# A change to a kernel

A Trainium2 kernel in raw Bass. Each change is traced through the code before it is run; then its result is given, and at the end why.

## The inputs

From the reference program:

~~~python
kernel_name = 'mk_seq_preln_d2_jaxref_r8_1abd85'
~~~

The reference program's inputs, by name, type and shape:

~~~text
L0_attn_z: float32 [2, 1024, 128]
L0_attn_wq: float32 [128, 64]
L0_attn_wk: float32 [128, 64]
L0_attn_wv: float32 [128, 64]
L0_attn_fcq_w: float32 [64, 1024]
L0_attn_fcq_b: float32 [1024]
L0_attn_fck_w: float32 [64, 1024]
L0_attn_fck_b: float32 [1024]
L0_attn_fcv_w: float32 [64, 1024]
L0_attn_fcv_b: float32 [1024]
L0_attn_fco_w: float32 [1024, 128]
L0_attn_fco_b: float32 [128]
L0_ffn_router_w: float32 [8, 128]
L0_ffn_up_proj: float32 [8, 128, 256]
L0_ffn_down_proj: float32 [8, 128, 128]
L1_attn_W_kv_down: float32 [128, 128]
L1_attn_W_k_up: float32 [128, 128]
L1_attn_W_v_up: float32 [128, 128]
L1_attn_W_q: float32 [128, 128]
L1_attn_W_q_rope: float32 [128, 32]
L1_attn_W_k_rope: float32 [128, 32]
L1_attn_W_o: float32 [128, 128]
L1_ffn_Wr1: float32 [128, 32]
L1_ffn_br1: float32 [32]
L1_ffn_Wr2: float32 [32, 8]
L1_ffn_br2: float32 [8]
L1_ffn_Ws1: float32 [128, 512]
L1_ffn_bs1: float32 [512]
L1_ffn_Ws2: float32 [512, 128]
L1_ffn_bs2: float32 [128]
L1_ffn_We1: float32 [8, 128, 512]
L1_ffn_be1: float32 [8, 512]
L1_ffn_We2: float32 [8, 512, 128]
L1_ffn_be2: float32 [8, 128]
~~~

## The kernel

This version passes the check below. Parts that the changes do not touch are left out, as marked.

~~~python
import numpy as np
from contextlib import ExitStack
import concourse.bass as bass
from concourse import mybir
F32 = mybir.dt.float32
F32R = mybir.dt.float32r
U32 = mybir.dt.uint32
ACT = mybir.ActivationFunctionType
ALU = mybir.AluOpType
AX = mybir.AxisListType
ds, ts = bass.ds, bass.ts
P = 128
E = 128
B, T = 2, 1024
N = B * T
NT = N // P
TT = T // P
BLK = 512
# ... lines 19 to 36 left out
        ins = nc.vector.bn_stats(m.stats[:, t, :], m.x[:, t, :])
# ... lines 38 to 40 left out
        ins = nc.vector.bn_aggr(m.mv[:, t, :], m.stats[:, t, :])
# ... lines 42 to 53 left out
        ins = nc.vector.tensor_scalar(m.xn[:, j % 2, t, :], m.x[:, at, :], m.mv[:, at, 0:1], m.rstd[:, at:at + 1],
                                      ALU.subtract, ALU.mult)
# ... lines 56 to 61 left out
        ins = nc.tensor.transpose(tr[j % 2][:, ts(t, P)], m.xn[:, j % 2, t, :], m.ident[:, :])
# ... lines 63 to 69 left out
def l0_prologue(nc, m, d):
    with ExitStack() as ctx:
        def sb(name, shape, dt=F32):
            return ctx.enter_context(nc.sbuf_tensor(name, shape, dt))
        def pb(name, shape):
            return ctx.enter_context(nc.psum_tensor(name, shape, F32))
# ... lines 76 to 96 left out
        def sem(name):
            return m.ctx.enter_context(nc.semaphore(name))
# ... lines 99 to 262 left out
def step_script(n):
    has = step_units(n + 1 < STEPS0, n > 0)
    out = []
    for kt in range(TT):
        for at, part in enumerate((("ST", kt, 0), ("ST", kt, 1), ("PV", kt - 1, 0), ("PV", kt - 1, 1))):
            if part[0] == "ST" or kt or n:
                out.append(part)
            out += [("UNIT",) + u for u in GAPS.get((kt, at), []) if u in has]
# ... lines 271 to 283 left out
def l0_attention(nc, m, d):
    with ExitStack() as ctx:
        def sb(name, shape, dt=F32):
            return ctx.enter_context(nc.sbuf_tensor(name, shape, dt))
        def sem(name):
            return m.ctx.enter_context(nc.semaphore(name))
        R2 = range(2)
        qq = [[sb(f"qq{a}{h}", [P, T], F32R) for h in R2] for a in R2]
        q2 = [[sb(f"q2_{a}{h}", [P, T], F32R) for h in R2] for a in R2]
        prob = [sb(f"prob{s}", [P, 2, T]) for s in range(4)]
        psum_k = [sb(f"psum_k{a}", [P, 2, T]) for a in R2]
# ... lines 295 to 305 left out
        st = [ctx.enter_context(nc.psum_tensor(f"st{h}", [P, BLK], F32)) for h in R2]
        pv = ctx.enter_context(nc.psum_tensor("pv", [P, T], F32))
        work = [ctx.enter_context(nc.psum_tensor(f"work{h}", [P, 2, BLK], F32)) for h in R2]
# ... lines 309 to 312 left out
        st_filled, exp_done, pv_done, ut_ready = sem("st_filled"), sem("exp_done"), sem("pv_done"), sem("ut_ready")
# ... lines 314 to 318 left out
        def _(sp):
# ... lines 320 to 324 left out
            def rows(k, u):
                sp.wait_ge(read, u + 1)
                for h in R2:
# ... lines 328 to 332 left out
            def sums(k, u):
# ... lines 334 to 340 left out
                for hh in R2:
# ... lines 342 to 358 left out
        def _(pool):
            for a in R2:
                for h in R2:
# ... lines 362 to 369 left out
            for n in range(STEPS0):
                total = psum_k[n % 2]
                for kt in range(1, TT):
                    for h in R2:
                        pool.wait_ge(exp_done, 4 * TT * n + 4 * kt + 2 + h + 1)
                        if kt == 1:
                            if h == 0 and n >= 2:
                                pool.wait_ge(filled, place(n - 1, ("l", 0)) + 1)
                            nc.gpsimd.tensor_tensor(total[:, h, :], prob[0][:, h, :], prob[1][:, h, :],
                                                    ALU.add).then_inc(summed, 1)
                        else:
                            pool.wait_ge(summed, per * n + 2 * (kt - 2) + h + 1)
                            nc.gpsimd.tensor_tensor(total[:, h, :], total[:, h, :], prob[kt % 4][:, h, :],
                                                    ALU.add).then_inc(summed, 1)
        @block.scalar
        def _(act):
            def project(k, j, u):
                act.wait_ge(filled, u + 1)
                for h in R2:
# ... lines 389 to 396 left out
            for u, (kind, x) in enumerate(in_psum(FIRST_UNITS)):
                if kind == "q":
                    project(0, x, u)
            for n in range(STEPS0):
                for what, *rest in step_script(n):
# ... lines 402 to 404 left out
                    elif what == "PV":
# ... lines 406 to 408 left out
                    else:
                        kt, j = rest
                        for h in R2:
# ... lines 412 to 415 left out
                            elif n:
                                act.wait_ge(pv_done, 2 * TT * (n - 1) + 2 * (kt + 4) + j + 1)
                                act.wait_ge(summed, 14 * (n - 1) + 2 * (kt + 3) + h + 1)
                            nc.scalar.activation(prob[kt % 4][:, h, ts(j, BLK)], st[h][:, :], ACT.Exp,
                                                 scale=D0 ** -0.5).then_inc(exp_done, 1)
            for j in R2:
                keep_product(STEPS0 - 1, j)
        @block.vector
        def _(v):
            def unit(kind, x, u, k):
                buf = work[u % 2]
                if kind == "q":
                    cols = ts(x, BLK)
                    for h in R2:
                        head = 2 * (k % PAIRS) + h
                        v.wait_ge(hi_done, 4 * k + 2 * x + h + 1)
                        ins = nc.vector.scalar_tensor_tensor(q2[k % 2][h][D0:P, cols], buf[D0:P, h, :],
# ... lines 433 to 435 left out
                elif kind == "s":
                    v.wait_ge(filled, u + 1)
                    nc.vector.reduce_max(mx[:, x % 2, :, x // 2], buf[:, :, :], AX.X).then_inc(read, 1)
# ... lines 439 to 442 left out
                elif kind == "m":
                    v.wait_ge(row_loaded, 80 * k + 16)
                    v.wait_ge(filled, u + 1)
                    nc.vector.scalar_tensor_tensor(mrow[:, :], buf[0:2 * TT, 0, 0:P], -1.0, tcol[:, :],
                                                   ALU.mult, ALU.subtract).then_inc(read, 1)
                elif kind == "l":
                    v.wait_ge(filled, u + 1)
                    nc.vector.tensor_copy(rsum[:, :], buf[:, 0, :]).then_inc(read, 1)
                elif kind == "r":
                    v.wait_ge(sums_moved, 64 * k + 16)
                    nc.vector.reciprocal(inv_c[:, :], sums_c[:, :]).then_inc(inv_ready, 1)
                elif kind == "n":
# ... lines 455 to 457 left out
                else:
                    v.wait_ge(filled, u + 1)
                    out = m.out_t[:, ds(batch(k), T)]
                    nc.vector.tensor_tensor(out, buf[:, :, :].rearrange("p a n -> p (a n)"), out, ALU.add
                                            ).then_inc(read, 1)
            def run(units, base, done, ahead):
                seen = 0
                for kind, x in units:
                    unit(kind, x, base + seen, done if kind in "lrng" else ahead)
# ... lines 467 to 473 left out
        def _(pe):
            def unit(kind, x, u, k):
                buf = work[u % 2]
                if u >= 2:
                    pe.wait_ge(read, u - 1)
                if kind == "q":
                    cols = ds(batch(k) + BLK * x, BLK)
                    for h in R2:
                        head = 2 * (k % PAIRS) + h
                        for part in R2:
                            ins = nc.tensor.matmul(buf[:, h, :],
                                                   m.w_all[:, head, part, :, :].rearrange("p a c -> p (a c)"),
                                                   m.aq[:, cols], start=(part == 0), stop=(part == 1))
                elif kind == "s":
# ... lines 488 to 491 left out
                    nc.tensor.matmul(buf[:, 0, :], qq[k % 2][0][0:D0, ts(t, P)], m.ak[0:D0, keys],
                                     start=True, stop=True)
                    ins = nc.tensor.matmul(buf[:, 1, :], qq[k % 2][1][D0:P, ts(t, P)], m.kb[D0:P, keys],
                                           start=True, stop=True)
                elif kind == "m":
                    pe.wait_ge(mmax_ready, k + 1)
                    ins = nc.tensor.matmul(buf[0:2 * TT, 0, 0:P], mmax[:, :, :].rearrange("p h t -> p (h t)"),
                                           m.ident[:, :], start=True, stop=True)
                elif kind == "l":
                    pe.wait_ge(summed, 14 * (k + 1))
                    for q in range(4):
                        ins = nc.tensor.matmul(buf[32 * q:32 * (q + 1), 0, :], ones[:, :],
                                               psum_k[k % 2][:, q // 2, ts(q % 2, BLK)], start=True, stop=True)
                else:
                    pe.wait_ge(norm_done, k + 1)
                    for j in R2:
                        ins = nc.tensor.matmul(buf[:, j, :], m.g_all[:, k % PAIRS, :], on[:, ts(j, BLK)],
                                               start=True, stop=True)
                ins.then_inc(filled, 1)
            def product(s, kt, j):
                pe.wait_ge(exp_done, 4 * TT * s + 4 * kt + 2 * j + 2)
                if kt == 0 and s:
                    pe.wait_ge(ut_ready, 2 * (s - 1) + j + 1)
                for h in R2:
                    ins = nc.tensor.matmul(pv[D0 * h:D0 * (h + 1), ts(j, BLK)], m.c_all[:, TT * (s // PAIRS) + kt, :],
                                           prob[kt % 4][:, h, ts(j, BLK)],
# ... lines 518 to 520 left out
            for u, (kind, x) in enumerate(in_psum(FIRST_UNITS)):
                unit(kind, x, u, 0)
            for n in range(STEPS0):
                for what, *rest in step_script(n):
# ... lines 525 to 528 left out
                    elif what == "PV":
                        kt, j = rest
                        product(n if kt >= 0 else n - 1, kt % TT, j)
                    else:
# ... lines 533 to 536 left out
                        for h in R2:
                            at = 4 * TT * n + 4 * kt + 2 * j + h
                            if at >= 2:
                                pe.wait_ge(exp_done, at - 1)
# ... lines 541 to 544 left out
            for j in R2:
# ... lines 546 to 549 left out
def residual_out(nc, m, d):
    with ExitStack() as ctx:
        ob = ctx.enter_context(nc.sbuf_tensor("ob", [P, BLK], F32))
        tr = ctx.enter_context(nc.psum_tensor("trr", [P, TPB, P], F32))
        def sem(name):
            return m.ctx.enter_context(nc.semaphore(name))
# ... lines 556 to 587 left out
def split_chunks(m):
    width = 9 * P
    out = []
    for arrays in m.split:
        flat = [a[:, :, :].rearrange("p u d -> p (u d)") for a in arrays]
        size = flat[0].shape[1]
        for at in range(0, size, width):
            out.append([a[:, at:min(at + width, size)] for a in flat])
# ... lines 596 to 600 left out
def router(nc, m, d, layer, w_dram, w1_dram, b1_dram, b2_dram):
    L = str(layer)
    with ExitStack() as ctx:
        def sb(name, shape, dt=F32):
            return ctx.enter_context(nc.sbuf_tensor(name + "_r" + L, shape, dt))
        def sem(name):
            return m.ctx.enter_context(nc.semaphore(name + "_r" + L))
# ... lines 608 to 627 left out
        step, shifted, exp_done, gate_ready = sem("step"), sem("shifted"), sem("exp_done"), sem("gate_ready")
        x_split, w_lead, experts_loaded = sem("x_split"), sem("w_lead"), sem("experts_loaded")
        sources = m.split
        m.split = [(sb(f"whole{n}", lead.shape), lead, rest) for n, (_, lead, rest) in enumerate(sources)]
# ... lines 632 to 637 left out
        def _(sp):
# ... lines 639 to 643 left out
            for (whole, _, _), (src, _, _) in zip(m.split, sources):
# ... lines 645 to 663 left out
        def _(v):
# ... lines 665 to 688 left out
            v.wait_ge(exp_done, 1)
# ... lines 690 to 705 left out
            else:
                nc.vector.tensor_tensor(col[:, 3, :], top[:, :, 1], top[:, :, 0], ALU.subtract).then_inc(shifted, 1)
                v.wait_ge(exp_done, 2)
# ... lines 709 to 724 left out
        def _(act):
# ... lines 726 to 741 left out
            nc.scalar.activation(ex[:, :, :], lg[:, :, :], ACT.Exp).then_inc(exp_done, 1)
            if layer == 1:
                act.wait_ge(shifted, 2)
                nc.scalar.activation(col[:, 7, :], col[:, 3, :], ACT.Exp, scale=1.0 / TOPK).then_inc(exp_done, 1)
# ... lines 746 to 769 left out
def experts0(nc, m, d):
    with ExitStack() as ctx:
        def sb(name, shape, dt=F32):
            return ctx.enter_context(nc.sbuf_tensor(name, shape, dt))
        def pb(name, shape):
            return ctx.enter_context(nc.psum_tensor(name, shape, F32))
        def sem(name):
            return m.ctx.enter_context(nc.semaphore(name))
# ... lines 778 to 863 left out
def l1_prologue(nc, m, d):
    with ExitStack() as ctx:
        def sb(name, shape, dt=F32):
            return ctx.enter_context(nc.sbuf_tensor(name, shape, dt))
        def pb(name, shape):
            return ctx.enter_context(nc.psum_tensor(name, shape, F32))
        def sem(name):
            return m.ctx.enter_context(nc.semaphore(name))
# ... lines 872 to 945 left out
                nc.scalar.copy(m.xt_all[:, ts(j, BLK)], tr[j % 2][:, :]).then_inc(xt_ready, 1)
            copy_xt(0)
            act.wait_ge(loaded, 16 * 8)
            for j in range(NBLK):
                if j + 1 < NBLK:
                    copy_xt(j + 1)
                act.wait_ge(ck_filled, j + 1)
                nc.scalar.copy(m.ck_all[:, ts(j, BLK)], ckp[:, :]).then_inc(ck_ready, 1)
                for u in (2 * j, 2 * j + 1):
                    act.wait_ge(rot_step, u + 1)
                    if u >= 2:
                        act.wait_ge(packed, u - 1)
                    c = 2 + 2 * rotary[u % 2][2]
                    nc.scalar.activation(low[u % 2][:, :], rot[u % 2][:, :], ACT.Copy, scale=m.coef[:, c:c + 1])
                    nc.scalar.copy(hi[u % 2][:, :], rot[u % 2][:, :]).then_inc(hi_ready, 1)
        @block.tensor
        def _(pe):
            transpose_block(nc, pe, m, 0, tr, xn_ready, xt_ready, transposed)
            pe.wait_ge(loaded, 16 * 8)
            for j in range(NBLK):
                if j + 1 < NBLK:
                    transpose_block(nc, pe, m, j + 1, tr, xn_ready, xt_ready, transposed)
                pe.wait_ge(xt_ready, j + 1)
                if j:
                    pe.wait_ge(ck_ready, j)
                nc.tensor.matmul(ckp[:, :], wkv[:, :], m.xt_all[:, ts(j, BLK)], start=True, stop=True
                                 ).then_inc(ck_filled, 1)
                for u in (2 * j, 2 * j + 1):
                    if u % 2:
                        pe.wait_ge(ck_ready, j + 1)
                        if j:
                            pe.wait_ge(v_read, j)
                        for t in range(TPB):
                            ins = nc.tensor.matmul(vp[:, t, :], m.ck_all[:, ts(TPB * j + t, P)], wv[:, :],
                                                   start=True, stop=True)
                        ins.then_inc(v_filled, 1)
                    if u >= 2:
                        pe.wait_ge(r_read, u - 1)
                    src, _, n = rotary[u % 2]
                    for s in range(2):
                        ins = nc.tensor.matmul(rp[u % 2][s][:, :], wrope[:, 2 * n + s, :], src[:, ts(j, BLK)],
                                               start=True, stop=True)
                    ins.then_inc(r_filled, 1)
def q_pieces(kt):
    lo = P * kt
    return [(lo, BLK), (BLK, T)] if lo < BLK else [(lo, T)]
def s_width(t):
    return (t + 1) * P
def streams1():
    scores = [("ST", n, kt, g) for n in range(STEPS1) for kt in range(TT) for g in range(4)]
    values = [("PV", n, kt, x) for n in range(STEPS1) for kt in range(TT) for x in range(len(q_pieces(kt)))]
    maxima = []
    for k in range(STEPS1):
        maxima += [("e", k, t, x) for t in range(TPB) for x in range(2)]
        for x in range(2):
            maxima += [("s", k, t, 2 * x + h) for h in range(2) for t in range(TPB, TT)] + [("m", k, x)]
    projections = [(kind, k, j) for k in range(STEPS1) for j in range(2) for kind in "kq"]
    return [scores, values, maxima, projections, [("t", k) for k in range(STEPS1)]]
def pass_time(width):
    return max(0.2, 0.24 * width / BLK)
def pe_time(item):
    kind = item[0]
    if kind == "ST":
        return sum(pass_time(hi - lo) for lo, hi in q_pieces(item[2]))
    if kind == "PV":
        lo, hi = q_pieces(item[2])[item[3]]
        return 0.15 + 0.95 * (hi - lo) / BLK
    if kind == "e":
        return 2 * pass_time(s_width(item[2]))
    if kind == "s":
        return pass_time(BLK) + pass_time(s_width(item[2]) - BLK)
    return {"k": 1.0, "q": 1.0, "m": 0.2, "t": 0.9}[kind]
def read_time(item):
    kind = item[0]
    if kind == "ST":
        return 0.17 + 0.85 * (T - P * item[2]) / T
    if kind in "es":
        return (2 if kind == "e" else 1) * (0.16 + s_width(item[2]) / 960)
    return {"k": 1.4, "q": 1.4, "m": 0.3, "t": 0.8, "PV": 0.0}[kind]
def banks_of(item):
# ... lines 1026 to 1031 stand in the diff
def plan1():
    queues = [list(s) for s in streams1()]
    order, place, before = [], {}, {}
    free, holder = [0.0] * BANKS, [None] * BANKS
    done, clock = {}, {"PE": 0.0, "ACT": 0.0, "DVE": 0.0, "POOL": 0.0}
    def ready(item):
        kind, n = item[0], item[1]
        if kind == "ST":
            back = TT * n + item[2] - 2
            need = [("row", n, item[3] // 2)]
            need += [("PV", back // TT, back % TT, len(q_pieces(back % TT)) - 1)] * (back >= 0)
        elif kind == "PV":
            need = [("masked", n, item[2])] + [("ut", n - 1)] * (n > 0)
        elif kind in "es":
            half = int(kind == "s")
            need = [("loaded", 4 * n + 2 * half + 1)] + [("freed", n - 2, half)] * (n >= 2)
        elif kind == "m":
            need = [("s", n, TT - 1, 2 * item[2] + h) for h in range(2)]
        elif kind == "t":
            need = [("ut", n)]
        else:
            at = 4 * n + 2 * item[2] + (kind == "q")
            need = [("ST", n - 2, 0, 3)] * (n >= 2) + [("head", at - 2)] * (at >= 2)
        return max([done[x] + TURN for x in need], default=0.0) if all(x in done for x in need) else None
    def choose(item):
        want = banks_of(item)
        sets = [(b,) for b in range(BANKS)] if want == 1 else [(b, b + 1) for b in range(0, BANKS, 2)] if want else [()]
        return min(sets, key=lambda s: (max([free[b] for b in s], default=0.0), -free[s[0] ^ 1] if want == 1 else 0))
    while any(queues):
        found = []
        for q in queues:
            at = ready(q[0]) if q else None
            if at is not None:
                banks = choose(q[0])
# ... lines 1066 to 1073 stand in the diff
        order.append(item)
        place[item] = banks[0] if banks else None
        before[item] = sorted({holder[b] for b in banks if holder[b] is not None})
        end = clock["PE"] = start + pe_time(item)
        if kind == "PV":
            done[item] = end
            if item[2] == TT - 1:
                clock["ACT"] = max(clock["ACT"], end + TURN, done.get(("t", n - 1), 0.0)) + 1.05
                done[("ut", n)] = clock["ACT"]
            continue
        eng = "ACT" if kind in ("ST", "k", "q") else "DVE"
        clock[eng] = max(clock[eng], end + TURN) + read_time(item)
        done[item] = clock[eng]
        for b in banks:
            free[b], holder[b] = clock[eng] + TURN, item
        if kind in "kq":
            maker = "POOL" if n else "DVE"
# ... lines 1091 to 1098 stand in the diff
            done[("row", n, item[2])] = clock["DVE"] + 2.4
    return order, place, before
ROPE_FILLS = [k for k in range(STEPS1) if k % QUADS < 2]
def rope_fills(k):
    return len([f for f in ROPE_FILLS if f <= k])
def l1_attention(nc, m, d):
    with ExitStack() as ctx:
        def sb(name, shape, dt=F32):
            return ctx.enter_context(nc.sbuf_tensor(name, shape, dt))
        def sem(name):
            return m.ctx.enter_context(nc.semaphore(name))
        R2, R4 = range(2), range(4)
        HEAD = 3 * DR
        ROW = HEAD + 3 * D1
        kk = [sb(f"l1_kk{a}", [P, 4, T], F32R) for a in R2]
        qq = [sb(f"l1_qq{a}", [P, 4, T], F32R) for a in R2]
        prob = [sb(f"l1_prob{s}", [P, 4, T]) for s in R2]
        low = [sb(f"l1_low{i}", [P, BLK]) for i in R2]
        hi = [sb(f"l1_hi{i}", [P, BLK], F32R) for i in R2]
        signed = sb("l1_signed", [P, BLK])
        head = [sb(f"l1_head{s}", [P, T], F32R) for s in R2]
        ut = sb("l1_ut", [P, T])
        mx = sb("l1_mx", [P, 4, TT])
        mrow = [sb(f"l1_mrow{pair}", [2 * TT, P], F32R) for pair in R2]
        rs = sb("l1_rs", [P, TT, 4])
        pv = ctx.enter_context(nc.psum_tensor("l1_pv", [P, T], F32))
        banks = [ctx.enter_context(nc.psum_tensor(f"l1_banks{i}", [P, T], F32)) for i in range(BANKS // 2)]
        order, place, before = plan1()
        read_units = [item for item in order if item[0] in "esmt"]
        unit_at = {item: i for i, item in enumerate(read_units)}
        order_at = {item: i for i, item in enumerate(order)}
        cleared, rope_copied, pv_cleared = sem("cleared1"), sem("rope_copied"), sem("pv_cleared1")
        rope_loaded, heads_loaded = ([sem(f"{name}_loaded1{j}") for j in R2] for name in ("rope", "heads"))
        row_loaded = [sem(f"row_loaded1{x}") for x in R2]
        filled, read = sem("work_filled1"), sem("work_read1")
        projected, halves, headed = sem("projected"), sem("halves"), sem("headed")
        rs_ready, signed_done = sem("rs_ready"), sem("signed_done")
        masked = sem("masked")
        st_filled, exp_done, pv_done, ut_ready = sem("st_filled1"), sem("exp_done1"), sem("pv_done1"), sem("ut_ready1")
        block = ctx.enter_context(nc.Block())
        def batch(k):
            return T * (k // QUADS)
# ... lines 1141 to 1146 stand in the diff
            return 4 * k + 2 * j + (kind == "q")
        def await_banks(pe, item):
            for holder in before[item]:
                if holder[0] == "ST":
                    pe.wait_ge(exp_done, score_at(*holder[1:]) + 1)
                elif holder[0] in "kq":
                    pe.wait_ge(halves, head_at(*holder) + 1)
                else:
                    pe.wait_ge(read, unit_at[holder] + 1)
        def after(item, n, kt):
            return item in (("ST", n, kt, 3), ("q", n + 2, kt // TPB)) and order_at[item] == max(
                order_at[("ST", n, kt, 3)], order_at[("q", n + 2, kt // TPB)])
        @block.sync
        def _(sp):
            def load_heads(k, j):
                half = ts(j, BLK)
                if k:
                    sp.wait_ge(heads_loaded[j], 128 * k)
                sp.wait_ge(headed, 4 * k + 2 * j + 2)
                for dst, src in ((kk, head[0]), (qq, head[1])):
                    for h in R4:
                        sp.dma_start(dst[k % 2][HEAD:P, h, half].bitcast(F32),
                                     src[32 * h:32 * (h + 1), half].bitcast(F32)).then_inc(heads_loaded[j], 16)
            def load_rope(k, j):
                sp.dma_start(qq[k % 2][0:HEAD, :, ts(j, BLK)].bitcast(F32),
                             m.qr[0:HEAD, ds(batch(k) + BLK * j, BLK)].unsqueeze(1)
                             .to_broadcast([HEAD, 4, BLK]).bitcast(F32)).then_inc(rope_loaded[j], 16)
            def max_rows(k, x):
                sp.wait_ge(read, unit_at[("m", k, x)] + 1)
                sp.dma_start(qq[k % 2][ROW:ROW + 1, 2 * x:2 * x + 2, :].bitcast(F32), mrow[x][:, :].bitcast(F32)
                             ).then_inc(row_loaded[x], 16)
            for k in R2:
                for j in R2:
                    load_rope(k, j)
                    sp.wait_ge(rope_loaded[j], 16 * (k + 1))
            for k in R2:
                for j in R2:
                    load_heads(k, j)
            for item in order:
                if item[0] == "m":
                    max_rows(item[1], item[2])
                for j, kt in enumerate((TPB - 1, TT - 1)):
                    for n in range(STEPS1 - 2):
                        if after(item, n, kt):
                            sp.wait_ge(st_filled, score_at(n, kt, 3) + 1)
                            if n + 2 in ROPE_FILLS:
                                load_rope(n + 2, j)
                            load_heads(n + 2, j)
            for j in R2:
                sp.wait_ge(rope_loaded[j], 16 * len(ROPE_FILLS))
                sp.wait_ge(heads_loaded[j], 128 * STEPS1)
            for x in R2:
                sp.wait_ge(row_loaded[x], 16 * STEPS1)
        @block.scalar
        def _(act):
            def project(item):
                kind, k, j = item
                at = head_at(*item)
                c = 6 + 2 * (kind == "q")
                one = m.coef[:, 10:11] if kind == "k" else m.coef[:, 11:12]
                act.wait_ge(projected, at + 1)
                if at >= 2:
                    act.wait_ge(headed, at - 1)
                nc.scalar.activation(low[at % 2][:, :], buffer(item), ACT.Identity, scale=m.coef[:, c:c + 1], bias=one)
                nc.scalar.copy(hi[at % 2][:, :], buffer(item)).then_inc(halves, 1)
            def exponential(item):
                _, n, kt, g = item
                act.wait_ge(st_filled, score_at(n, kt, g) + 1)
                if TT * n + kt >= 2:
                    act.wait_ge(pv_done, TT * n + kt - 1)
                nc.scalar.activation(prob[kt % 2][:, g, P * kt:T], buffer(item)[:, P * kt - T:], ACT.Exp,
                                     scale=SCALE1).then_inc(exp_done, 1)
            def keep_product(k):
                act.wait_ge(pv_done, TT * (k + 1))
                if k:
                    act.wait_ge(read, unit_at[("t", k - 1)] + 1)
                nc.scalar.copy(ut[:, :], pv[:, :]).then_inc(ut_ready, 1)
            for g in R4:
                nc.scalar.copy(kk[0][0:HEAD, g, 0:BLK], m.kr[0:HEAD, 0:BLK].bitcast(F32)).then_inc(rope_copied, 1)
            for item in order:
                if item[0] == "ST":
                    exponential(item)
                elif item[0] in "kq":
                    project(item)
                elif item[0] == "PV" and item[2] == TT - 1:
                    keep_product(item[1])
        @block.gpsimd
        def _(pool):
            def copy_rope(k, j):
                for g in R4:
                    nc.gpsimd.tensor_copy(kk[k % 2][0:HEAD, g, ts(j, BLK)],
                                          m.kr[0:HEAD, ds(batch(k) + BLK * j, BLK)].bitcast(F32)
                                          ).then_inc(rope_copied, 1)
            def put_head(item):
                kind, k, j = item
                c, at = 7 + 2 * (kind == "q"), head_at(*item)
                pool.wait_ge(headed, at)
                pool.wait_ge(halves, at + 1)
                nc.gpsimd.tensor_scalar(signed[:, :], hi[at % 2][:, :].bitcast(F32), m.coef[:, c:c + 1], None,
                                        ALU.mult).then_inc(signed_done, 1)
                pool.wait_ge(heads_loaded[j], 128 * k)
# ... lines 1248 to 1258 stand in the diff
            copy_rope(1, 1)
# ... lines 1260 to 1267 stand in the diff
                            pool.wait_ge(st_filled, score_at(n, kt, 3) + 1)
                            copy_rope(n + 2, j)
        @block.vector
        def _(v):
            def put_first_head(item):
                kind, k, j = item
                c, at = 7 + 2 * (kind == "q"), head_at(*item)
                v.wait_ge(halves, at + 1)
                nc.vector.scalar_tensor_tensor(head[kind == "q"][:, ts(j, BLK)], hi[at % 2][:, :].bitcast(F32),
                                               m.coef[:, c:c + 1], low[at % 2][:, :], ALU.mult, ALU.add
                                               ).then_inc(headed, 1)
            def unit(item):
                kind, k = item[:2]
                buf = buffer(item)
                v.wait_ge(filled, unit_at[item] + 1)
# ... lines 1283 to 1289 stand in the diff
                    ins.then_inc(read, 1)
                elif kind == "m":
                    x = item[2]
                    if k:
                        v.wait_ge(row_loaded[x], 16 * k)
                    nc.vector.tensor_scalar(mrow[x][:, :], buf[0:2 * TT, 0:P], -1.0, None, ALU.mult).then_inc(read, 1)
                else:
                    parts = buf.rearrange("p (t g c) -> p t g c", t=TT, g=4)
                    nc.vector.reciprocal(rs[:, :, :], parts[:, :, :, D1]).then_inc(rs_ready, 1)
                    v.wait_ge(rs_ready, k + 1)
                    nc.vector.tensor_tensor(m.attn[:, ds(TT * (k // QUADS), TT), k % QUADS, :, :], parts[:, :, :, 0:D1],
                                            rs[:, :, :].unsqueeze(3).to_broadcast([P, TT, 4, D1]),
                                            ALU.mult).then_inc(read, 1)
            nc.vector.memset(pv[:, :], 0.0).then_inc(pv_cleared, 1)
            for item in order:
                if item[0] in "kq" and item[1] == 0:
                    put_first_head(item)
                elif item[0] in "esmt":
                    unit(item)
        @block.tensor
        def _(pe):
            def score(out, k, g, t, width):
                for lo in range(0, width, BLK):
                    end = min(width, lo + BLK)
                    ins = nc.tensor.matmul(out[:, lo:end], qq[k % 2][:, g, ts(t, P)], kk[k % 2][:, g, lo:end],
                                           start=True, stop=True)
                return ins
            def project(item):
                kind, k, j = item
                w, src = (m.wk_all, m.ck_all) if kind == "k" else (m.wq_all, m.xt_all)
                await_banks(pe, item)
                nc.tensor.matmul(buffer(item), w[:, k % QUADS, :], src[:, ds(batch(k) + BLK * j, BLK)],
                                 start=True, stop=True).then_inc(projected, 1)
            def transposed_scores(item):
                _, n, kt, g = item
                if kt == 0 and g % 2 == 0:
                    pe.wait_ge(row_loaded[g // 2], 16 * (n + 1))
                await_banks(pe, item)
                buf = buffer(item)
                for lo, end in q_pieces(kt):
                    at = lo if kt < TPB else lo - BLK
                    ins = nc.tensor.matmul(buf[:, at:at + end - lo], kk[n % 2][:, g, ts(kt, P)], qq[n % 2][:, g, lo:end],
                                           start=True, stop=True)
                ins.then_inc(st_filled, 1)
            def unit(item):
                kind, k = item[:2]
                await_banks(pe, item)
                buf = buffer(item)
                if kind in "es":
                    if item[2] % TPB == 0 and item[3] == 0:
                        half = int(kind == "s")
                        pe.wait_ge(rope_loaded[half], 16 * rope_fills(k))
# ... lines 1342 to 1349 stand in the diff
                    x = item[2]
                    pe.wait_ge(read, unit_at[("s", k, TT - 1, 2 * x + 1)] + 1)
                    ins = nc.tensor.matmul(buf[0:2 * TT, 0:P], mx[:, 2 * x:2 * x + 2, :].rearrange("p h t -> p (h t)"),
                                           m.ident[:, :], start=True, stop=True)
                else:
                    pe.wait_ge(ut_ready, k + 1)
                    for t in range(TT):
                        ins = nc.tensor.transpose(buf[:, ts(t, P)], ut[:, ts(t, P)], m.ident[:, :])
                ins.then_inc(filled, 1)
# ... lines 1359 to 1365 stand in the diff
                        else:
                            pe.wait_ge(pv_cleared, 1)
                lo, hi_ = q_pieces(kt)[piece]
                for g in R4:
                    ins = nc.tensor.matmul(pv[32 * g:32 * g + 2 * D1, lo:hi_],
                                           m.v_all[:, k // QUADS, k % QUADS, kt, g, :], prob[kt % 2][:, g, lo:hi_],
                                           start=(kt == 0), stop=(kt == TT - 1 or (kt == 3 and lo < BLK)))
                if piece == len(q_pieces(kt)) - 1:
                    ins.then_inc(pv_done, 1)
            for item in order:
                if item[0] == "ST":
                    transposed_scores(item)
                elif item[0] == "PV":
                    product(item)
                elif item[0] in "kq":
                    project(item)
                else:
                    unit(item)
def l1_output(nc, m, d):
    with ExitStack() as ctx:
        wo = ctx.enter_context(nc.sbuf_tensor("wo", [P, E], F32))
        at = [ctx.enter_context(nc.sbuf_tensor(f"at{i}", [P, BLK], F32)) for i in range(2)]
        tr = [ctx.enter_context(nc.psum_tensor(f"tr_o{i}", [P, BLK], F32)) for i in range(2)]
        out = [ctx.enter_context(nc.psum_tensor(f"out_o{i}", [P, TPB, E], F32)) for i in range(2)]
        def sem(name):
            return m.ctx.enter_context(nc.semaphore(name))
        loaded, transposed, at_ready, out_filled, added = (sem("wo_loaded"), sem("tr_o"), sem("at_ready"),
                                                           sem("out_filled"), sem("added_o"))
        block = ctx.enter_context(nc.Block())
        @block.sync
        def _(sp):
            sp.dma_start(wo[:, :], d["wo"]).then_inc(loaded, 16)
        @block.tensor
        def _(pe):
            pe.wait_ge(loaded, 16)
            for j in range(NBLK):
                if j >= 2:
                    pe.wait_ge(at_ready, j - 1)
                for t in range(TPB):
                    src = m.attn[:, TPB * j + t, :, :, :].rearrange("p a b c -> p (a b c)")
                    ins = nc.tensor.transpose(tr[j % 2][:, ts(t, P)], src, m.ident[:, :])
                ins.then_inc(transposed, 1)
                pe.wait_ge(at_ready, j + 1)
                if j >= 2:
                    pe.wait_ge(added, j - 1)
                for t in range(TPB):
                    ins = nc.tensor.matmul(out[j % 2][:, t, :], at[j % 2][:, ts(t, P)], wo[:, :], start=True, stop=True)
                ins.then_inc(out_filled, 1)
        @block.scalar
        def _(act):
            for j in range(NBLK):
                act.wait_ge(transposed, j + 1)
                if j >= 2:
                    act.wait_ge(out_filled, j - 1)
                nc.scalar.copy(at[j % 2][:, :], tr[j % 2][:, :]).then_inc(at_ready, 1)
        @block.vector
        def _(v):
            for j in range(NBLK):
                v.wait_ge(out_filled, j + 1)
                xs = m.x[:, TPB * j:TPB * (j + 1), :]
                nc.vector.tensor_tensor(xs, out[j % 2][:, :, :], xs, ALU.add).then_inc(added, 1)
def experts1(nc, m, d):
    with ExitStack() as ctx:
        def sb(name, shape, dt=F32):
            return ctx.enter_context(nc.sbuf_tensor(name, shape, dt))
        def pb(name, shape):
            return ctx.enter_context(nc.psum_tensor(name, shape, F32))
        def sem(name):
            return m.ctx.enter_context(nc.semaphore(name))
        UNITS = (NEXP + 1) * CH
        R = 5
        s = [sb(f"silu1_{i}", [P, BLK]) for i in range(R)]
        lead = [sb(f"silu1_lead{i}", [P, BLK], F32R) for i in range(R)]
        rest = [sb(f"silu1_rest{i}", [P, BLK], F32R) for i in range(R)]
        ob = sb("ob1", [P, BLK])
        hp = [pb(f"hid1_{i}", [P, BLK]) for i in range(R)]
        out = pb("out1", [P, BLK])
        tr = pb("tr_e1", [P, TPB, P])
        up_done, silu_done, gated, down_done = sem("up_done1"), sem("silu_done1"), sem("gated1"), sem("down_done1")
        lead_done, rest_done = sem("lead_done1"), [sem("rest_done_even"), sem("rest_done_odd")]
# ... lines 1446 to 1525 left out
def build(nc, d):
    with ExitStack() as ctx:
        m = Mem()
        m.ctx = ctx
        def sb(name, shape, dt=F32):
            return ctx.enter_context(nc.sbuf_tensor(name, shape, dt))
# ... lines 1532 to 1534 left out
        with ExitStack() as layer:
            def sl(name, shape, dt=F32):
                return layer.enter_context(nc.sbuf_tensor(name, shape, dt))
# ... lines 1538 to 1549 left out
        with ExitStack() as layer:
            def sl(name, shape, dt=F32):
                return layer.enter_context(nc.sbuf_tensor(name, shape, dt))
# ... lines 1553 to 1562 left out
        with ExitStack() as layer:
            def sl(name, shape, dt=F32):
                return layer.enter_context(nc.sbuf_tensor(name, shape, dt))
# ... lines 1566 to 1578 left out
        with ExitStack() as layer:
            def sl(name, shape, dt=F32):
                return layer.enter_context(nc.sbuf_tensor(name, shape, dt))
# ... lines 1582 to 1677 left out
    ins, feed = {}, {}
# ... lines 1679 to 1681 left out
        ins[name] = nc.dram_tensor("in_" + name, a.shape, _mybir.dt.float32, kind="ExternalInput").ap()
# ... lines 1683 to 1690 left out
~~~

## The check

Each version is built for the chip and then run in the instruction-level simulator with its race detector on. The run must end, and the outputs must be finite and agree with the reference within bounds. A version can fail by a data race, a semaphore race, a deadlock, NaN or inf, wrong values, a read of memory that it has not written, or a refusal by the build. The simulator fills memory that was never written with NaN and refuses most reads of bytes that still belong to an earlier tile.

## Change 1, to the kernel above

~~~diff
--- before.py
+++ after.py
@@ -1026,6 +1026,8 @@
     kind = item[0]
     if kind == "ST":
         return 1 if item[2] >= TPB else 2
+    if kind == "e":
+        return 1 if 2 * s_width(item[2]) <= BLK else 2
     return {"PV": 0, "k": 1, "q": 1, "m": 1}.get(kind, 2)
 BANKS = 6
 TURN = 0.2
@@ -1066,8 +1068,8 @@
                 start = max([clock["PE"], at] + [free[b] for b in banks])
                 eng = "ACT" if q[0][0] in ("ST", "k", "q") else "DVE"
                 waiting = max(0.0, clock[eng] - start)
-                rank = {"PV": 1.0, "k": 0.0, "q": 0.0}.get(q[0][0], waiting)
-                found.append((start + rank * 0.3, len(found), start, q, banks))
+                rank = {"PV": 1.5, "k": 0.6, "q": 0.6}.get(q[0][0], waiting)
+                found.append((start + rank * 0.1, len(found), start, q, banks))
         _, _, start, q, banks = min(found)
         item = q.pop(0)
         kind, n = item[0], item[1]
@@ -1091,8 +1093,10 @@
             made = clock[maker] = max(clock[maker], clock["ACT"] + TURN) + (3.0 if n else 0.8)
             done[("head", 4 * n + 2 * item[2] + (kind == "q"))] = made
             done[("loaded", 4 * n + 2 * item[2] + (kind == "q"))] = made + 3.0
-        if kind == "ST" and item[3] == 3:
-            clock["POOL"] = done[("masked", n, item[2])] = max(clock["POOL"], clock["ACT"] + TURN) + 1.5
+        if kind == "ST":
+            clock["POOL"] = max(clock["POOL"], clock["ACT"] + TURN) + 0.5
+            if item[3] == 3:
+                done[("masked", n, item[2])] = clock["POOL"]
         if kind == "ST" and item[3] == 3 and item[2] % TPB == TPB - 1:
             done[("freed", n, item[2] // TPB)] = clock["PE"] + 3.0
         if kind == "m":
@@ -1141,6 +1145,9 @@
         def buffer(item):
             b = place[item]
             return banks[b // 2][:, BLK * (b % 2):BLK * (b % 2) + BLK * banks_of(item)]
+        def halves_of(item):
+            size = BLK * banks_of(item) // 2
+            return [buffer(item)[:, ts(h, size)] for h in range(2)]
         def score_at(n, kt, g):
             return 4 * (TT * n + kt) + g
         def head_at(kind, k, j):
@@ -1248,11 +1255,11 @@
                 pool.wait_ge(signed_done, at - 3)
                 nc.gpsimd.tensor_tensor(head[kind == "q"][:, ts(j, BLK)], signed[:, :], low[at % 2][:, :], ALU.add
                                         ).then_inc(headed, 1)
-            def hide_later(n, kt):
-                pool.wait_ge(exp_done, score_at(n, kt, 3) + 1)
-                diagonal = prob[kt % 2][:, :, P * kt:P * (kt + 1)]
-                nc.gpsimd.affine_select(diagonal, diagonal, [[0, 4], [1, P]], ALU.is_ge, 0.0, base=0,
-                                        channel_multiplier=-1).then_inc(masked, 1)
+            def hide_later(n, kt, g):
+                pool.wait_ge(exp_done, score_at(n, kt, g) + 1)
+                diagonal = prob[kt % 2][:, g, P * kt:P * (kt + 1)]
+                nc.gpsimd.affine_select(diagonal, diagonal, [[1, P]], ALU.is_ge, 0.0, base=0, channel_multiplier=-1
+                                        ).then_inc(masked, 1)
             pool.wait_ge(rope_copied, 4)
             copy_rope(0, 1)
             copy_rope(1, 0)
@@ -1260,8 +1267,8 @@
             for item in order:
                 if item[0] in "kq" and item[1]:
                     put_head(item)
-                elif item[0] == "ST" and item[3] == 3:
-                    hide_later(item[1], item[2])
+                elif item[0] == "ST":
+                    hide_later(*item[1:])
                 for j, kt in enumerate((TPB - 1, TT - 1)):
                     for n in range(STEPS1 - 2):
                         if item == ("ST", n, kt, 3) and n + 2 in ROPE_FILLS:
@@ -1283,7 +1290,7 @@
                 if kind in "es":
                     t = item[2]
                     hidden = m.causal[:, T - s_width(t):T]
-                    parts = [(item[3], buf)] if kind == "s" else [(2 * item[3] + h, buf[:, ts(h, BLK)]) for h in R2]
+                    parts = [(item[3], buf)] if kind == "s" else list(zip((2 * item[3], 2 * item[3] + 1), halves_of(item)))
                     for g, scores in parts:
                         ins = nc.vector.tensor_tensor_reduce(scores[:, 0:s_width(t)], scores[:, 0:s_width(t)], hidden, 1.0,
                                                              -3e38, ALU.add, ALU.max, mx[:, g, t:t + 1])
@@ -1342,8 +1349,8 @@
                         pe.wait_ge(rope_copied, 8 * rope_fills(k) - 4 + 4 * half)
                         pe.wait_ge(heads_loaded[half], 128 * (k + 1))
                 if kind == "e":
-                    for h in R2:
-                        ins = score(buf[:, ts(h, BLK)], k, 2 * item[3] + h, item[2], s_width(item[2]))
+                    for h, out in enumerate(halves_of(item)):
+                        ins = score(out, k, 2 * item[3] + h, item[2], s_width(item[2]))
                 elif kind == "s":
                     ins = score(buf, k, item[3], item[2], s_width(item[2]))
                 elif kind == "m":
@@ -1359,7 +1366,7 @@
             def product(item):
                 _, k, kt, piece = item
                 if piece == 0:
-                    pe.wait_ge(masked, TT * k + kt + 1)
+                    pe.wait_ge(masked, 4 * (TT * k + kt + 1))
                     if kt == 0:
                         if k:
                             pe.wait_ge(ut_ready, k)
~~~

### Trace

1. Hunks in diff order.
 - `banks_of`: an "e" item takes 1 bank when `2 * s_width(t) <= BLK`, else 2.
 - `plan1` ranking: PV rank 1.5, k/q 0.6, factor 0.1. This alters `order`, `place` and `before`.
 - `plan1` Pool clock: advances per ST; `done[("masked",...)]` still appears at g == 3.
 - `halves_of`: slices `buffer(item)` into two equal parts.
 - `hide_later`: one head per call, pattern `[[1, P]]`, one `masked` increment per head. The Pool loop calls it for every ST.
 - DVE and PE "e" code use `halves_of`.
 - `product` waits `masked` at `4 * (TT * k + kt + 1)`.

2. Shapes of the packed item. `s_width(t) = 128(t+1)`. For t=0, 2*128=256 gives one bank; for t=1, 2*256=512 gives one bank; for t=2, 768 gives two; for t=3, 1024 gives two. `size = BLK * banks_of(item) // 2` is 256 or 512. Head 0 lies at columns 0..255 and head 1 at 256..511 in the packed case; the widest packed score is 256, so no overlap and no bank crossing. At t=3 the width is 512 in a 512-column half. PE and DVE call the same function, and head numbers are `2*item[3]+h` on both sides. The slices agree.

3. Do two `start=True` matmuls in one bank damage each other? The Trainium skill's PSUM page says `first_mm` clears bits, not data, and warns about a group that is still open. Each score here is a single matmul with `start=True, stop=True` on disjoint columns; nothing accumulates later. Head 0's data stays, head 1 overwrites its own columns. Closed.

4. Can DVE touch the bank while PE fills its second half? `ins.then_inc(filled, 1)` sits on the last matmul, PE matmuls complete in program order, and DVE waits `filled >= unit_at[item] + 1`. In the other direction, `read` is attached to the second reduction. The next tenant of the bank waits through `await_banks`.

5. Does `before` stay complete with mixed bank counts? Suppose e(0,0,0) takes bank 0 and a k item bank 1. A later pair item on (0,1) gets both holders, since `holder[b]` is kept per bank, and waits `read` and `halves`. A one-bank "e" waits only for its own bank, and `buffer` yields only that bank: `BLK*(b%2)` with length 512. Tuples of one kind have equal field types, so `sorted` compares without error. The neighbour bank of the same tensor may be used by ACT or PE at once, but it is a different bank. Closed.

6. Mask. The old view was `[P,4,P]` with `[[0,4],[1,P]]`; the new one is `[P,P]` with `[[1,P]]`. The value is `i - p`, kept when >= 0: query i at or after key p, identical for each head. The operand is SBUF, so Pool may reach it.

7. Counts of `masked`. (k=0, kt=0): four increments, PE waits 4. (0,3): 16. (1,2): 4*(8+2+1)=44, and 11 groups of four have been issued. At the last pair k=STEPS1-1, kt=7, the wait is 4*TT*STEPS1, exactly the total. All increments come from Pool in scores order, since the ST queue lists g innermost. Group g waits `exp_done >= score_at+1`; for (0,0): 1,2,3,4. PE's wait for the fourth increment therefore covers all four exponentials and all four masks.

8. Does an early mask race with ACT? While Pool masks g=0, ACT writes g=1: different rows of `prob`. Slot reuse: exp (0,2,g) waits `pv_done >= 1`; that product waited `masked >= 4`; Pool's next mask of that slot waits the new exp. The chain covers Pool's former writes. Adjacent Pool selects touch disjoint columns, so the cross-core warning for consecutive Pool instructions finds no shared bytes.

9. Can the new Pool waits close a cycle? Pool, ACT, PE and DVE all walk `order`. Pool at ST waits ACT's same item, ACT waits PE's same item and `pv_done` of two steps back, which `ready` places earlier. The exception to the walk is sync: it runs `load_heads(1, 1)` before any `max_rows`, waiting `headed >= 8`. If ST(0,0,0) preceded q(1,1) in `order`, PE would block on `row_loaded` for ever. The weights changed, so the position needs a hand run.

10. Projection times: at0 starts 0, ACT 2.6, head 3.6. at1: ACT 4.0, head 5.0, loaded 8.0. at2 starts 3.8, ACT 6.4, head 7.4; at3: ACT 7.8, head 8.8. at4 starts 7.6, ACT 10.2, head 13.4 on POOL; at5 head 16.4; at6 ready 13.6; at7 = q(1,1) ready near 16.6. Rows: "e" starts after 8.2 and needs about 7.9 of DVE in total; the eight "s" items before m(0,0) about 8.2; then m and 2.4, so `row` is near 27. The k/q penalty is 0.06, and a single bank frees no later than a pair, so q(1,1) cannot slip ten units. ST(0,0,0) remains after it.

11. Can `plan1` run out of ready items? `ready` tests membership of predecessors only; banks merely delay. Changing weights cannot empty `found` while predecessors complete. The "masked" key is still made after ST g=3.

12. Another order assumption: `keep_product(k)` waits `read` of t(k-1), yet `ready` for PV does not require that t. For a cycle, t(k-1) would have to fall after PV(k,7). It becomes ready at `ut(k-1)` + 0.2, and eight kt rounds of ST and PV with advancing PE starts follow. A free pair costs a few units at worst, and the ranking is dominated by start, more so with factor 0.1. Not fully run by hand, but the gap is about a whole step.

13. `mx` reuse: e(k+1) follows m(k,1) in the maxima queue; DVE's write waits `filled` of e(k+1), after PE finished the m matmul. For qq/kk refills, `after` picks the later of ST and q in the new order, and Pool's `copy_rope` still waits `st_filled` at g=3. "e" of step n needs `freed(n-2)`. All hold for any order `ready` permits.

14. Weighing. The riskiest new access is Pool's per-head select on `prob`, closed by `exp_done` at `score_at+1` and `masked` at multiples of four. The packed bank is closed by `filled` and `read`. The residual risk is a changed plan order that breaks an unstated precedence (steps 9 and 12); the estimates leave wide margin. The forecast is a pass.

Verdict before the run: it passes the check (chance of passing: 88 in 100).

### Result

The version passed the check.

## Why change 1 passed

A near version deadlocked:

~~~text
DeadlockException: Deadlock detected!
simulate(): machine quiescent with 23 timeline(s) still parked — deadlock:
  core 0 I-10113: parked on SemWait { wait: SyncWait { sync_type: semaphore, id: 204, ant_name: Some("exp_done1"), wait_mode: sem_ge_imm, wait_value: Some(3), wait_reg: None }, receive_overhead_ns: 35 }
  core 0 I-10854: parked on SemWait { wait: SyncWait { sync_type: semaphore, id: 195, ant_name: Some("work_filled1"), wait_mode: sem_ge_imm, wait_value: Some(26), wait_reg: None }, receive_overhead_ns: 7 }
[cut]
~~~

From that version to this one:

~~~diff
--- before.py
+++ after.py
@@ -1095,5 +1095,7 @@
             done[("loaded", 4 * n + 2 * item[2] + (kind == "q"))] = made + 3.0
         if kind == "ST":
-            clock["POOL"] = done[("masked", n, item[2])] = max(clock["POOL"], clock["ACT"] + TURN) + 0.5
+            clock["POOL"] = max(clock["POOL"], clock["ACT"] + TURN) + 0.5
+            if item[3] == 3:
+                done[("masked", n, item[2])] = clock["POOL"]
         if kind == "ST" and item[3] == 3 and item[2] % TPB == TPB - 1:
             done[("freed", n, item[2] // TPB)] = clock["PE"] + 3.0
~~~

The place most likely to break was the planner's agreement with the new counts. `product` now waits `masked` at `4 * (TT * k + kt + 1)`, and each head's ST supplies one increment through `hide_later`. PE therefore may meet a PV only after all four STs of its kt. `ready` tests key presence (`all(x in done for x in need)`), so `if item[3] == 3:` around `done[("masked", n, item[2])]` keeps PV behind the g=3 item.

The near version wrote that key at every g, so PV could be planned after an earlier head. Its message fits. An instruction is parked on `exp_done1` >= 3, which is `score_at(0, 0, 2) + 1`, Pool's wait for g=2 of (0,0). Likely PV(0,0,0) stood before ST(0,0,2): PE waited `masked` >= 4, Pool waited for the third exponential, ACT for a score PE had not issued. The PE entry is not among the printed lines. The `work_filled1` >= 26 wait is likely DVE, starved by the same stopped PE.

The deciding rule comes from the code: a wait for four increments must follow, in PE's order, the four items that cause them. The older kernel was protected by the same g=3 condition on the key.

On a chip. No chip run of this version is shown, and a pass in the simulator leaves that open.

The trace in hindsight. Step 11 holds the deciding line, "The "masked" key is still made after ST g=3", but uses it only to show that the planner does not run dry. Step 7 counts the four increments. No step joins the two into PE's order: step 9, on cycles, never asks whether PV can precede ST g=1..3.

Step 10: "`row` is near 27" is low. DVE starts its first reduction at 8.8 at the earliest; 7.9 and 8.2 bring 24.9, m ends near 25.8, plus 2.4 gives 28.2. The margin over 16.6 grows.

Step 10's slip bound and step 12's "Not fully run by hand" rest on estimates. The simulator pass settles both ordering doubts for this plan.

To carry over. When a per-group semaphore signal is split into per-head signals and a planner fixes the engine order, check that the planner's readiness key appears only after the last head whose increment the consumer's wait counts.
